# A change to a kernel

A Trainium2 kernel in Tile for eight cores. Each change is traced through the code before it is run; then its result is given, and at the end why.

## The inputs

From the reference program:

~~~python
kernel_name = 'mk_decoder_postln_d1_seqx_r4_af434f'
~~~

The reference program's inputs, by name, type and shape, before any split over the cores:

~~~text
x: bfloat16 [8, 256, 512]
ctx_512: bfloat16 [8, 256, 128]
L0_attn_w_in: bfloat16 [2048, 512]
L0_attn_w_out: bfloat16 [512, 1024]
L0_attn_conv_w: bfloat16 [1024, 1, 4]
L0_attn_conv_b: bfloat16 [1024]
L0_attn_D: bfloat16 [1024]
L0_xattn_Wq: bfloat16 [512, 512]
L0_xattn_Wkv_expand: bfloat16 [1024, 128]
L0_xattn_Wout: bfloat16 [512, 512]
L0_ffn_W_router: bfloat16 [512, 8]
L0_ffn_We_gate: bfloat16 [8, 512, 352]
L0_ffn_We_up: bfloat16 [8, 512, 352]
L0_ffn_We_down: bfloat16 [8, 352, 512]
L0_ffn_Ws_gate: bfloat16 [512, 704]
L0_ffn_Ws_up: bfloat16 [512, 704]
L0_ffn_Ws_down: bfloat16 [704, 512]
~~~

## The kernel

This version passes the check below.

~~~python
import concourse.bass as bass
import concourse.tile as tile
from concourse import mybir
from concourse.masks import make_identity
from concourse.libnrt import PhysicalAddress
from concourse.replica_groups import get_dma_mask_from_physical, logical_to_physical_core_id
BF = mybir.dt.bfloat16
F32 = mybir.dt.float32
ACT = mybir.ActivationFunctionType
ALU = mybir.AluOpType
AX = mybir.AxisListType
NEG = -1.0e30
CAP = 64
def input_shard_spec():
    b = ("core_a", "core_b", "hbm")
    h, ab = "hbm", ("core_a", "core_b")
    return {"x": (b, None, None), "ctx_512": (b, None, None), "L0_attn_w_out": (None, b), "L0_attn_D": (b,),
            "L0_xattn_Wq": (h, ab), "L0_xattn_Wout": (h, ab), "L0_xattn_Wkv_expand": (b, None)}
def weave(*gens):
    live = list(gens)
    while live:
        for g in list(live):
            try:
                next(g)
                yield
            except StopIteration:
                live.remove(g)
def drain(*gens):
    for g in gens:
        for _ in g:
            pass
def kernel(tc, ins, outs):
    nc = tc.nc
    out = outs[0]
    V, S, G, T, D = nc.vector, nc.scalar, nc.gpsimd, nc.tensor, nc.sync
    with tc.sbuf_pool(name="w", bufs=1) as wp, tc.sbuf_pool(name="a", bufs=1) as ap_, \
            tc.sbuf_pool(name="r", bufs=4) as rp, tc.psum_pool(name="ps", bufs=8) as pp:
        def ps(shape, dtype=F32):
            return pp.tile(shape, dtype, name="ps", tag="ps")
        flip = [0]
        def evac(o, i):
            flip[0] ^= 1
            if flip[0]:
                V.tensor_copy(o, i)
            else:
                S.copy(o, i)
        ident = wp.tile([128, 128], BF, name="ident")
        make_identity(nc, ident[:])
        x_sb = ap_.tile([128, 2, 512], BF, name="x_sb")
        D.dma_start(out=x_sb[:], in_=ins["x"][0].rearrange("(t p) c -> p t c", p=128))
        wo_s = wp.tile([128, 4, 128], BF, name="wo_s")
        D.dma_start(out=wo_s[:], in_=ins["L0_attn_w_out"].rearrange("(k p) d -> p k d", p=128))
        wq_s = wp.tile([128, 2, 128], BF, name="wq_s")
        S.dma_start(out=wq_s[:], in_=ins["L0_xattn_Wq"].rearrange("(k p) d -> p k d", p=128))
        wx_s = wp.tile([128, 2, 128], BF, name="wx_s")
        S.dma_start(out=wx_s[:], in_=ins["L0_xattn_Wout"].rearrange("(k p) d -> p k d", p=128))
        wkv_s = wp.tile([128, 128], BF, name="wkv_s")
        S.dma_start(out=wkv_s[:], in_=ins["L0_xattn_Wkv_expand"][:, :])
        dd = wp.tile([128, 1], BF, name="dd")
        G.dma_start(out=dd[:], in_=ins["L0_attn_D"].rearrange("(p k) -> p k", k=1), allow_slow_non_contiguous=True)
        win_n = wp.tile([128, 16, 512], BF, name="win_n", tag="A")
        win_src = ins["L0_attn_w_in"].rearrange("(k p) c -> p k c", p=128)
        for i in range(8):
            (S if i % 2 else D).dma_start(out=win_n[:, 2 * i:2 * i + 2, :], in_=win_src[:, 2 * i:2 * i + 2, :])
        cwr = wp.tile([8, 4 * 128], BF, name="cwr")
        G.dma_start(out=cwr[:], in_=ins["L0_attn_conv_w"].rearrange("(k p) o j -> k (p o j)", p=128))
        cbr = wp.tile([8, 128], BF, name="cbr")
        G.dma_start(out=cbr[:], in_=ins["L0_attn_conv_b"].rearrange("(k p) -> k p", p=128))
        ctx_sb = ap_.tile([128, 2, 128], BF, name="ctx_sb")
        D.dma_start(out=ctx_sb[:], in_=ins["ctx_512"][0].rearrange("(t p) c -> p t c", p=128))
        wr = wp.tile([128, 4, 8], BF, name="wr")
        D.dma_start(out=wr[:], in_=ins["L0_ffn_W_router"].rearrange("(k p) e -> p k e", p=128))
        wsg = wp.tile([128, 4, 704], BF, name="wsg")
        D.dma_start(out=wsg[:], in_=ins["L0_ffn_Ws_gate"].rearrange("(k p) h -> p k h", p=128))
        wsu = wp.tile([128, 4, 704], BF, name="wsu")
        D.dma_start(out=wsu[:], in_=ins["L0_ffn_Ws_up"].rearrange("(k p) h -> p k h", p=128))
        wsd = wp.tile([128, 6, 512], BF, name="wsd")
        V.memset(wsd[0:64, 5, :], 0.0)
        D.dma_start(out=wsd[:, 0:5, :], in_=ins["L0_ffn_Ws_down"][0:640, :].rearrange("(k p) h -> p k h", p=128))
        D.dma_start(out=wsd[64:128, 5, :], in_=ins["L0_ffn_Ws_down"][640:704, :])
        weg = wp.tile([128, 4, 2816], BF, name="weg")
        weu = wp.tile([128, 4, 2816], BF, name="weu")
        wed = wp.tile([128, 8, 3, 512], BF, name="wed", tag="A")
        wed_src = ins["L0_ffn_We_down"]
        for e in range(8):
            D.dma_start(out=weg[:, :, 352 * e:352 * e + 352], in_=ins["L0_ffn_We_gate"][e].rearrange("(k p) h -> p k h", p=128))
            D.dma_start(out=weu[:, :, 352 * e:352 * e + 352], in_=ins["L0_ffn_We_up"][e].rearrange("(k p) h -> p k h", p=128))
        for i in range(2):
            es = slice(4 * i, 4 * i + 4)
            for c in range(2):
                D.dma_start(out=wed[:, es, c, :], in_=wed_src[es, 128 * c:128 * c + 128, :].rearrange("e p c -> p e c"))
            D.dma_start(out=wed[32:128, es, 2, :], in_=wed_src[es, 256:352, :].rearrange("e p c -> p e c"))
        mask = wp.tile([128, 4, 128], BF, name="mask")
        G.memset(mask[:], 0.0)
        G.affine_select(out=mask[:], in_=mask[:], compare_op=ALU.is_ge, fill=NEG, base=0, pattern=[[0, 4], [-1, 128]], channel_multiplier=1)
        tri = wp.tile([128, 128], BF, name="tri")
        G.memset(tri[:], 1.0)
        G.affine_select(out=tri[:], in_=tri[:], compare_op=ALU.is_ge, fill=0.0, base=0, pattern=[[1, 128]], channel_multiplier=-1)
        iota_f = wp.tile([128, CAP], F32, name="iota_f")
        G.iota(iota_f[:], pattern=[[1, CAP]], base=1, channel_multiplier=0, allow_small_or_imprecise_dtypes=True)
        iota = wp.tile([128, CAP], BF, name="iota")
        V.tensor_copy(iota[:], iota_f[:])
        sel4 = wp.tile([128, 4, 128], BF, name="sel4")
        V.tensor_copy(sel4[:, :, :], ident[:, 0:4].unsqueeze(2).broadcast_to([128, 4, 128]))
        for r in range(1, 4):
            V.tensor_copy(sel4[32 * r:32 * r + 32, :, :], ident[32 * r:32 * r + 32, 32 * r:32 * r + 4].unsqueeze(2).broadcast_to([32, 4, 128]))
        mhalf = wp.tile([128, 1], F32, name="mhalf")
        V.memset(mhalf[:], -0.5)
        mine = wp.tile([128, 1152], BF, name="mine")
        every = wp.tile([128, 8, 1152], BF, name="every")
        xT = wp.tile([128, 4, 256], BF, name="xT", tag="XT")
        p = ps([128, 4, 256], BF)
        for t in range(2):
            for c in range(4):
                T.transpose(p[:, c, 128 * t:128 * t + 128], x_sb[:, t, 128 * c:128 * c + 128], ident[:])
        V.tensor_copy(xT[:, 0:2], p[:, 0:2])
        S.copy(xT[:, 2:4], p[:, 2:4])
        p = ps([128, 8, 128], BF)
        p2 = ps([128, 128], BF)
        for c in range(4):
            T.transpose(p[:, c, :], wo_s[:, c, :], ident[:])
        for c in range(2):
            T.transpose(p[:, 4 + c, :], wq_s[:, c, :], ident[:])
            T.transpose(p[:, 6 + c, :], wx_s[:, c, :], ident[:])
        T.transpose(p2[:], wkv_s[:], ident[:])
        V.tensor_scalar(mine[:, 0:512], p[:, 0:4, :].rearrange("p a b -> p (a b)"), dd[:], None, op0=ALU.mult)
        S.copy(mine[:, 512:1024], p[:, 4:8, :].rearrange("p a b -> p (a b)"))
        V.tensor_copy(mine[:, 1024:1152], p2[:])
        with tc.collective(replica_groups=[list(range(8))], shared_outs=[every[:]], sems=1) as cc:
            cc.remote_dma_broadcast_einops(every[:], mine[:], remote_sem=cc.sems[0], repeat="R p f -> S p R f")
            cc.wait_inc(cc.sems[0], 16, acquire=[every[:]])
        cw = wp.tile([128, 5, 8], F32, name="cw")
        p = ps([128, 5, 8], BF)
        for j in range(4):
            T.transpose(p[:, j, :], cwr[:].rearrange("k (p j) -> k p j", j=4)[:, :, j], ident[0:8, 0:8])
        T.transpose(p[:, 4, :], cbr[:], ident[0:8, 0:8])
        V.tensor_copy(cw[:], p[:])
        diag = wp.tile([128, 8, 4, 128], BF, name="diag", tag="DG")
        def mkdiag(dt):
            for k in range(4):
                (V if k < 2 else G).tensor_scalar(diag[:, dt, k, :], ident[:], cw[:, k, dt:dt + 1], None, op0=ALU.mult)
        winT = wp.tile([128, 4, 2048], BF, name="winT", tag="B")
        xi = wp.tile([128, 8, 260], BF, name="xi", tag="XI")
        V.memset(xi[:, :, 0:4], 0.0)
        sg = wp.tile([128, 8, 256], BF, name="sg", tag="SG")
        hT = ap_.tile([128, 8, 256], BF, name="hT")
        def win_T(i):
            p = ps([128, 4, 256], BF)
            for j in range(2):
                for c in range(4):
                    T.transpose(p[:, c, 128 * j:128 * j + 128], win_n[:, 2 * i + j, 128 * c:128 * c + 128], ident[:])
            evac(winT[:, :, 256 * i:256 * i + 256], p[:])
        def inproj(i):
            p = ps([128, 2, 256])
            for j in range(2):
                o = 256 * i + 128 * j
                for c in range(4):
                    T.matmul(p[:, j, :], winT[:, c, o:o + 128], xT[:, c, :], start=(c == 0), stop=(c == 3))
            if i < 4:
                V.tensor_copy(xi[:, 2 * i:2 * i + 2, 4:260], p[:])
            else:
                S.activation(sg[:, 2 * i - 8:2 * i - 6, :], p[:], ACT.Silu)
        def conv(i):
            p = ps([128, 2, 256])
            for j in range(2):
                dt = 2 * i + j
                for k in range(4):
                    T.matmul(p[:, j, :], diag[:, dt, k, :], xi[:, dt, 1 + k:257 + k], start=(k == 0), stop=(k == 3))
            sc = rp.tile([128, 2, 256], BF, name="sc", bufs=2)
            for j in range(2):
                dt = 2 * i + j
                S.activation(sc[:, j, :], p[:, j, :], ACT.Silu, bias=cw[:, 4, dt:dt + 1])
            V.tensor_tensor(hT[:, 2 * i:2 * i + 2, :], sc[:], sg[:, 2 * i:2 * i + 2, :], op=ALU.mult)
        for i in range(8):
            win_T(i)
            mkdiag(i)
            if i:
                inproj(i - 1)
            if i >= 5:
                conv(i - 5)
        inproj(7)
        conv(3)
        ctxT = ap_.tile([128, 256], BF, name="ctxT")
        kT = ap_.tile([128, 4, 256], BF, name="kT")
        va = ap_.tile([128, 2, 16, 33], BF, name="va")
        def ctx_kv():
            p = ps([128, 2, 128], BF)
            for t in range(2):
                T.transpose(p[:, t, :], ctx_sb[:, t, :], ident[:])
            evac(ctxT[:], p[:].rearrange("p a b -> p (a b)"))
            yield
            for i in range(2):
                p = ps([128, 2, 256])
                for j in range(2):
                    T.matmul(p[:, j, :], every[:, 2 * i + j, 1024:1152], ctxT[:], start=True, stop=True)
                evac(kT[:, 2 * i:2 * i + 2, :], p[:])
            V.memset(va[:, :, :, 32:33], 1.0)
            for t in range(2):
                p = ps([128, 16, 32])
                T.matmul(p[:].rearrange("p a b -> p (a b)"), ctxT[:, 128 * t:128 * t + 128], every[:, 4:8, 1024:1152], start=True, stop=True)
                evac(va[:, t, :, 0:32], p[:])
        def ln_stats(v):
            st = rp.tile([128, 6], F32, name="st")
            V.bn_stats(st[:], v)
            mv = rp.tile([128, 2], F32, name="mv")
            V.bn_aggr(mv[:], st[:])
            rs = rp.tile([128, 1], F32, name="rs")
            V.tensor_scalar(rs[:], mv[:, 1:2], 1e-5, None, op0=ALU.add)
            G.tensor_tensor(rs[:], rs[:], mhalf[:], op=ALU.pow)
            return mv, rs
        def layernorm_split(v, hi, lo):
            mv, rs = ln_stats(v)
            V.tensor_scalar(hi, v, mv[:, 0:1], rs[:], op0=ALU.subtract, op1=ALU.mult)
            nb = rp.tile([128, 1], F32, name="nb")
            V.scalar_tensor_tensor(nb[:], mv[:, 0:1], -1.0, rs[:], op0=ALU.mult, op1=ALU.mult)
            y32 = rp.tile([128, 512], F32, name="y32", bufs=2)
            S.activation(y32[:], v, ACT.Identity, bias=nb[:], scale=rs[:])
            G.tensor_tensor(lo, y32[:], hi, op=ALU.subtract)
        def transpose_act(dst, src):
            p = ps([128, 4, 128], BF)
            for c in range(4):
                T.transpose(p[:, c, :], src[:, 128 * c:128 * c + 128], ident[:])
            evac(dst, p[:])
        x1h = ap_.tile([128, 2, 512], BF, name="x1h")
        x1l = ap_.tile([128, 2, 512], BF, name="x1l")
        x1T = ap_.tile([128, 2, 4, 128], BF, name="x1T")
        def outproj(t):
            p = ps([128, 512])
            T.matmul(p[:], ident[:], x_sb[:, t, :], start=True, stop=False)
            for k in range(8):
                T.matmul(p[:], hT[:, k, 128 * t:128 * t + 128], every[:, k, 0:512], start=False, stop=(k == 7))
            layernorm_split(p[:], x1h[:, t, :], x1l[:, t, :])
        outproj(0)
        outproj(1)
        drain(ctx_kv())
        x2h = ap_.tile([128, 2, 512], BF, name="x2h")
        x2l = ap_.tile([128, 2, 512], BF, name="x2l")
        x2T = ap_.tile([128, 2, 4, 128], BF, name="x2T")
        x2lT = wp.tile([128, 2, 4, 128], BF, name="x2lT", tag="XT")
        pT0 = wp.tile([128, 2, 16, 128], BF, name="pT0", tag="DG")
        pT1 = wp.tile([128, 16, 128], BF, name="pT1", tag="C")
        G.memset(wed[0:32, :, 2, :], 0.0)
        isd = 1.0 / (32.0 ** 0.5)
        def attention(t):
            nk = 128 * (t + 1)
            tp = 4 if t == 0 else 2
            transpose_act(x1T[:, t], x1h[:, t, :])
            yield
            qT = rp.tile([128, 4, 128], BF, name="qT", bufs=2)
            p = ps([128, 4, 128])
            for j in range(4):
                for c in range(4):
                    T.matmul(p[:, j, :], every[:, 2 * c + j // 2, 512 + 128 * (j % 2):640 + 128 * (j % 2)], x1T[:, t, c, :], start=(c == 0), stop=(c == 3))
            evac(qT[:], p[:])
            yield
            nm = rp.tile([128, 4, 32], BF, name="nm", bufs=2)
            V.memset(nm[:], 0.0)
            for t0 in range(0, 4, tp):
                banks = [ps([128, tp, nk]) for r in range(4)]
                for r in range(4):
                    T.matmul(banks[r][:, :, nk - 128:nk], ident[:], mask[:, 0:tp, :], start=True, stop=False, skip_group_check=True)
                for j in range(tp):
                    for r in range(4):
                        rr = slice(32 * r, 32 * r + 32)
                        T.matmul(banks[r][:, j, :], qT[rr, t0 + j, :], kT[rr, t0 + j, 0:nk], start=False, stop=(j == tp - 1), skip_group_check=True)
                for r in range(4):
                    V.tensor_reduce(nm[:, r, t0:t0 + tp], banks[r][:], axis=AX.X, op=ALU.max, negate=True)
                yield
            p = ps([128, 128], BF)
            T.transpose(p[:], nm[:].rearrange("p a b -> p (a b)"), ident[:])
            nmT = rp.tile([128, 128], BF, name="nmT", bufs=2)
            V.tensor_copy(nmT[:], p[:])
            pT = [pT0[:, t], pT1[:]][0:t + 1]
            for kt in range(t + 1):
                yield
                ks = slice(128 * kt, 128 * kt + 128)
                banks = [ps([128, 4, 128]) for r in range(4)]
                for j in range(4):
                    for r in range(4):
                        rr = slice(32 * r, 32 * r + 32)
                        T.matmul(banks[r][:, j, :], kT[rr, j, ks], qT[rr, j, :], start=(j == 0), stop=False, skip_group_check=True)
                for j in range(4):
                    for r in range(4):
                        rr = slice(32 * r, 32 * r + 32)
                        T.matmul(banks[r][:, j, :], sel4[rr, j, :], nmT[rr, :], start=False, stop=(j == 3), skip_group_check=True)
                for r in range(4):
                    pr = pT[kt][:, 4 * r:4 * r + 4, :]
                    S.activation(pr, banks[r][:], ACT.Exp, scale=isd)
                    if kt == t:
                        G.affine_select(out=pr, in_=pr, compare_op=ALU.is_ge, fill=0.0, base=0, pattern=[[0, 4], [1, 128]], channel_multiplier=-1)
            yield
            po = [ps([128, 8, 33]), ps([128, 8, 33])]
            for h in range(16):
                r, j = h % 4, h // 4
                for kt in range(t + 1):
                    T.matmul(po[h // 8][:, h % 8, :], pT[kt][:, 4 * r + j, :], va[:, kt, h, :], start=(kt == 0 and h % 8 == 0), stop=(kt == t), skip_group_check=True)
            o_n = rp.tile([128, 16, 32], BF, name="o_n", bufs=2)
            rc = rp.tile([128, 16], F32, name="rc")
            for i, q in enumerate(po):
                V.reciprocal(rc[:, 8 * i:8 * i + 8], q[:, :, 32])
                V.tensor_tensor(o_n[:, 8 * i:8 * i + 8, :], q[:, :, 0:32], rc[:, 8 * i:8 * i + 8].unsqueeze(2).broadcast_to([128, 8, 32]), op=ALU.mult)
            yield
            oT = rp.tile([128, 4, 128], BF, name="oT", bufs=2)
            transpose_act(oT[:], o_n[:].rearrange("p a b -> p (a b)"))
            yield
            p = ps([128, 512])
            T.matmul(p[:], ident[:], x1h[:, t, :], start=True, stop=False)
            T.matmul(p[:], ident[:], x1l[:, t, :], start=False, stop=False)
            for c in range(4):
                T.matmul(p[:], oT[:, c, :], every[:, 2 * c:2 * c + 2, 768:1024], start=False, stop=(c == 3))
            layernorm_split(p[:], x2h[:, t, :], x2l[:, t, :])
            yield
            transpose_act(x2T[:, t], x2h[:, t, :])
            yield
            transpose_act(x2lT[:, t], x2l[:, t, :])
        def router(t, st):
            p = ps([128, 8])
            for c in range(4):
                T.matmul(p[:], x2T[:, t, c, :], wr[:, c, :], start=(c == 0), stop=False)
            for c in range(4):
                T.matmul(p[:], x2lT[:, t, c, :], wr[:, c, :], start=False, stop=(c == 3))
            lg = rp.tile([128, 8], F32, name="lg")
            V.tensor_copy(lg[:], p[:])
            m8 = rp.tile([128, 8], F32, name="m8")
            V.max(m8[:], lg[:])
            mk = rp.tile([128, 8], BF, name="mk")
            V.tensor_scalar(mk[:], lg[:], m8[:, 1:2], None, op0=ALU.is_ge)
            ex = rp.tile([128, 8], F32, name="ex")
            V.tensor_scalar(ex[:], lg[:], m8[:, 0:1], None, op0=ALU.subtract)
            sm = rp.tile([128, 1], F32, name="sm")
            S.activation(ex[:], ex[:], ACT.Exp, accum_out=sm[:])
            yield
            p = ps([128, 8])
            T.matmul(p[:], tri[:], mk[:], start=True, stop=True)
            pos = rp.tile([128, 8], BF, name="pos")
            V.tensor_tensor(pos[:], p[:], mk[:], op=ALU.mult)
            P = rp.tile([128, 8, CAP], BF, name="P", bufs=2)
            V.tensor_tensor(P[:], iota[:].unsqueeze(1).broadcast_to([128, 8, CAP]), pos[:].unsqueeze(2).broadcast_to([128, 8, CAP]), op=ALU.is_equal)
            V.reciprocal(sm[:], sm[:])
            cmb = rp.tile([128, 8], BF, name="cmb")
            V.scalar_tensor_tensor(cmb[:], ex[:], sm[:], mk[:], op0=ALU.mult, op1=ALU.mult)
            Pc = rp.tile([128, 8, CAP], BF, name="Pc", bufs=2)
            G.tensor_tensor(Pc[:], P[:], cmb[:].unsqueeze(2).broadcast_to([128, 8, CAP]), op=ALU.mult)
            st["P"], st["Pc"] = P, Pc
            yield
        def silu_mul(dst, pg, pu, n):
            th = rp.tile([128, n], BF, name="th%d" % n, bufs=2)
            S.activation(th[:], pg, ACT.Tanh, scale=0.5)
            w = rp.tile([128, n], BF, name="w%d" % n, bufs=2)
            V.scalar_tensor_tensor(w[:], th[:], 1.0, pg, op0=ALU.add, op1=ALU.mult)
            V.scalar_tensor_tensor(dst, w[:], 0.5, pu, op0=ALU.mult, op1=ALU.mult)
        def shared(t, st):
            hs = hs_all[:, t]
            st["hs"] = hs
            for g in range(2):
                pg, pu = ps([128, 3, 128]), ps([128, 3, 128])
                for w, p in ((wsg, pg), (wsu, pu)):
                    for j in range(3):
                        o = min(128 * (3 * g + j), 576)
                        for c in range(4):
                            T.matmul(p[:, j, :], w[:, c, o:o + 128], x2T[:, t, c, :], start=(c == 0), stop=(c == 3))
                    yield
                silu_mul(hs[:, 3 * g:3 * g + 3, :].rearrange("p a b -> p (a b)"), pg[:].rearrange("p a b -> p (a b)"), pu[:].rearrange("p a b -> p (a b)"), 384)
        def experts(t, st):
            P, Pc = st["P"], st["Pc"]
            Xg = wp.tile([128, 4, 8 * CAP], BF, name="Xg", tag="SG")
            for c in range(4):
                p = ps([128, 8 * CAP])
                T.matmul(p[:], x2h[:, t, 128 * c:128 * c + 128], P[:].rearrange("p e s -> p (e s)"), start=True, stop=True)
                evac(Xg[:, c, :], p[:])
            yield
            PcT = rp.tile([128, 4, 128], BF, name="PcT", bufs=1)
            transpose_act(PcT[:], Pc[:].rearrange("p e s -> p (e s)"))
            hr = wp.tile([128, 8, 3, CAP], BF, name="hr", tag="Q1")
            for i in range(4):
                pg, pu = ps([128, 2, 3, CAP]), ps([128, 2, 3, CAP])
                for w, p in ((weg, pg), (weu, pu)):
                    for j in range(2):
                        e = 2 * i + j
                        for k in range(3):
                            o = 352 * e + min(128 * k, 224)
                            for c in range(4):
                                T.matmul(p[:, j, k, :], w[:, c, o:o + 128], Xg[:, c, CAP * e:CAP * e + CAP], start=(c == 0), stop=(c == 3))
                    yield
                f = "p a b c -> p (a b c)"
                silu_mul(hr[:, 2 * i:2 * i + 2].rearrange(f), pg[:].rearrange(f), pu[:].rearrange(f), 384)
            Y = wp.tile([128, 4, 512], BF, name="Y", tag="XI")
            for i in range(4):
                p = ps([128, 512])
                for k in range(3):
                    for j in range(2):
                        T.matmul(p[64 * j:64 * j + 64, :], hr[:, 2 * i + j, k, :], wed[:, 2 * i + j, k, :], start=(k == 0), stop=(k == 2), skip_group_check=True)
                evac(Y[:, i, :], p[:])
                yield
            hs = st["hs"]
            p = ps([128, 512])
            T.matmul(p[:], ident[:], x2h[:, t, :], start=True, stop=False)
            for k in range(6):
                T.matmul(p[:], hs[:, k, :], wsd[:, k, :], start=False, stop=False)
            for i in range(4):
                T.matmul(p[:], PcT[:, i, :], Y[:, i, :], start=False, stop=(i == 3))
            mv, rs = ln_stats(p[:])
            y = ap_.tile([128, 512], BF, name="y%d" % t)
            V.tensor_scalar(y[:], p[:], mv[:, 0:1], rs[:], op0=ALU.subtract, op1=ALU.mult)
            st["y"] = y
        def gather_all(t, y):
            ev = wp.tile([128, 8, 512], BF, name="ev%d" % t, tag="B")
            with tc.collective(replica_groups=[list(range(8))], shared_outs=[ev[:]], sems=1) as cc:
                cc.remote_dma_broadcast_einops(ev[:], y[:], remote_sem=cc.sems[0], repeat="R p f -> S p R f")
                cc.wait_inc(cc.sems[0], 16, acquire=[ev[:]])
            for r in range(0, 8, 4):
                (D if r else S).dma_start(out=out[r:r + 4, 128 * t:128 * t + 128, :].rearrange("r p c -> p r c"), in_=ev[:, r:r + 4, :])
        hs_all = wp.tile([128, 2, 6, 128], BF, name="hs", tag="Q2")
        s0, s1 = {}, {}
        def chain(*fs):
            for f in fs:
                yield from f() if callable(f) else f
        def lag(n):
            for _ in range(n):
                yield
        drain(weave(chain(attention(0), weave(router(0, s0), shared(0, s0)), lambda: experts(0, s0)), chain(lag(3), attention(1), router(1, s1))))
        gather_all(0, s0["y"])
        drain(shared(1, s1))
        drain(experts(1, s1))
        gather_all(1, s1["y"])
~~~

## The check

Each version is built for the chip and then run in the instruction-level simulator with its race detector on. The run must end, and the outputs must be finite and agree with the reference within bounds. A version can fail by a data race, a semaphore race, a deadlock, NaN or inf, wrong values, a read of memory that it has not written, or a refusal by the build. The simulator fills memory that was never written with NaN and refuses most reads of bytes that still belong to an earlier tile. Tile gives a tile its slot at its first write; tiles of one tag take their slots in the order in which the code first writes them, while other ready work may be reordered; a deadlock over slots is found when the kernel is built. The race detector takes semaphore waits and drains, with what follows from them, as order. Queue order serves between TensorE's matmuls and transposes, except in the row-tile case below; on another engine it does not order a compute instruction's write after an earlier compute instruction's read, whatever the distance. It also counts as data races, when nothing orders them, two engines on one PSUM bank and 32-partition quadrant, reads included; two matmuls from different row tiles of one tiling mode into one bank and quadrant; and two Pool instructions in which different Q7 cores both read or both write the same 16 partitions, the cores being counted from each operand's start partition. A wait on an engine's compute instruction covers its earlier compute instructions. Most reads of SBUF or PSUM bytes last written under another tensor's name are refused, padding included.

## Change 1, to the kernel above

~~~diff
--- before.py
+++ after.py
@@ -106,7 +106,7 @@
             V.tensor_copy(sel4[32 * r:32 * r + 32, :, :], ident[32 * r:32 * r + 32, 32 * r:32 * r + 4].unsqueeze(2).broadcast_to([32, 4, 128]))
         mhalf = wp.tile([128, 1], F32, name="mhalf")
         V.memset(mhalf[:], -0.5)
-        mine = wp.tile([128, 1152], BF, name="mine")
+        mine = wp.tile([128, 1152], BF, name="mine", tag="Q1")
         every = wp.tile([128, 8, 1152], BF, name="every")
         xT = wp.tile([128, 4, 256], BF, name="xT", tag="XT")
         p = ps([128, 4, 256], BF)
@@ -123,63 +123,75 @@
             T.transpose(p[:, 4 + c, :], wq_s[:, c, :], ident[:])
             T.transpose(p[:, 6 + c, :], wx_s[:, c, :], ident[:])
         T.transpose(p2[:], wkv_s[:], ident[:])
-        V.tensor_scalar(mine[:, 0:512], p[:, 0:4, :].rearrange("p a b -> p (a b)"), dd[:], None, op0=ALU.mult)
+        V.tensor_scalar(mine[:, 0:512], p[:, 0:4, :].rearrange("p a b -> p (a b)"), dd[:], 0.25, op0=ALU.mult, op1=ALU.mult)
         S.copy(mine[:, 512:1024], p[:, 4:8, :].rearrange("p a b -> p (a b)"))
         V.tensor_copy(mine[:, 1024:1152], p2[:])
         with tc.collective(replica_groups=[list(range(8))], shared_outs=[every[:]], sems=1) as cc:
             cc.remote_dma_broadcast_einops(every[:], mine[:], remote_sem=cc.sems[0], repeat="R p f -> S p R f")
             cc.wait_inc(cc.sems[0], 16, acquire=[every[:]])
-        cw = wp.tile([128, 5, 8], F32, name="cw")
-        p = ps([128, 5, 8], BF)
+        cw = wp.tile([128, 4, 8], F32, name="cw")
+        p = ps([128, 4, 8], BF)
         for j in range(4):
             T.transpose(p[:, j, :], cwr[:].rearrange("k (p j) -> k p j", j=4)[:, :, j], ident[0:8, 0:8])
-        T.transpose(p[:, 4, :], cbr[:], ident[0:8, 0:8])
+        selb = wp.tile([8, 8, 128], BF, name="selb", tag="Q2")
+        V.tensor_copy(selb[:], ident[0:8, 0:8].unsqueeze(2).broadcast_to([8, 8, 128]))
         V.tensor_copy(cw[:], p[:])
         diag = wp.tile([128, 8, 4, 128], BF, name="diag", tag="DG")
         def mkdiag(dt):
             for k in range(4):
                 (V if k < 2 else G).tensor_scalar(diag[:, dt, k, :], ident[:], cw[:, k, dt:dt + 1], None, op0=ALU.mult)
         winT = wp.tile([128, 4, 2048], BF, name="winT", tag="B")
-        xi = wp.tile([128, 8, 260], BF, name="xi", tag="XI")
-        V.memset(xi[:, :, 0:4], 0.0)
-        sg = wp.tile([128, 8, 256], BF, name="sg", tag="SG")
-        hT = ap_.tile([128, 8, 256], BF, name="hT")
+        xi = [wp.tile([128, 8, 132], BF, name="xi%d" % t, tag="XI%d" % t) for t in range(2)]
+        V.memset(xi[0][:, :, 0:4], 0.0)
+        hT = [ap_.tile([128, 8, 128], BF, name="hT%d" % t) for t in range(2)]
         def win_T(i):
             p = ps([128, 4, 256], BF)
             for j in range(2):
                 for c in range(4):
                     T.transpose(p[:, c, 128 * j:128 * j + 128], win_n[:, 2 * i + j, 128 * c:128 * c + 128], ident[:])
             evac(winT[:, :, 256 * i:256 * i + 256], p[:])
-        def inproj(i):
-            p = ps([128, 2, 256])
-            for j in range(2):
-                o = 256 * i + 128 * j
-                for c in range(4):
-                    T.matmul(p[:, j, :], winT[:, c, o:o + 128], xT[:, c, :], start=(c == 0), stop=(c == 3))
-            if i < 4:
-                V.tensor_copy(xi[:, 2 * i:2 * i + 2, 4:260], p[:])
-            else:
-                S.activation(sg[:, 2 * i - 8:2 * i - 6, :], p[:], ACT.Silu)
-        def conv(i):
-            p = ps([128, 2, 256])
-            for j in range(2):
-                dt = 2 * i + j
-                for k in range(4):
-                    T.matmul(p[:, j, :], diag[:, dt, k, :], xi[:, dt, 1 + k:257 + k], start=(k == 0), stop=(k == 3))
-            sc = rp.tile([128, 2, 256], BF, name="sc", bufs=2)
-            for j in range(2):
-                dt = 2 * i + j
-                S.activation(sc[:, j, :], p[:, j, :], ACT.Silu, bias=cw[:, 4, dt:dt + 1])
-            V.tensor_tensor(hT[:, 2 * i:2 * i + 2, :], sc[:], sg[:, 2 * i:2 * i + 2, :], op=ALU.mult)
-        for i in range(8):
-            win_T(i)
-            mkdiag(i)
-            if i:
-                inproj(i - 1)
-            if i >= 5:
-                conv(i - 5)
-        inproj(7)
-        conv(3)
+        def glu1(z):
+            th = rp.tile([128, 512], F32, name="th", tag="th", bufs=2)
+            S.activation(th[:], z, ACT.Tanh, scale=0.5)
+            w = rp.tile([128, 512], BF, name="w", tag="w", bufs=4)
+            V.scalar_tensor_tensor(w[:], th[:], 1.0, z, op0=ALU.add, op1=ALU.mult)
+            return w
+        def mixer(t):
+            ts_ = slice(128 * t, 128 * t + 128)
+            sg = []
+            for g in (0, 1, 2, 3):
+                p = ps([128, 4, 128])
+                for j in range(4):
+                    if t == 0 and j % 2 == 0:
+                        win_T(2 * g + j // 2)
+                        mkdiag(2 * g + j // 2)
+                        yield
+                for j in range(4):
+                    o = 512 * g + 128 * j
+                    for c in range(4):
+                        T.matmul(p[:, j, :], winT[:, c, o:o + 128], xT[:, c, ts_], start=(c == 0), stop=(c == 3))
+                if g < 2:
+                    evac(xi[t][:, 4 * g:4 * g + 4, 4:132], p[:])
+                    if t == 0:
+                        G.tensor_copy(xi[1][:, 4 * g:4 * g + 4, 0:4], xi[0][:, 4 * g:4 * g + 4, 128:132])
+                else:
+                    sg.append(glu1(p[:].rearrange("p a b -> p (a b)")))
+                yield
+            for g in range(2):
+                p = ps([128, 4, 128])
+                T.matmul(p[:], cbr[:], selb[:, 4 * g:4 * g + 4, :], start=True, stop=False, skip_group_check=True)
+                for j in range(4):
+                    for k in range(4):
+                        T.matmul(p[:, j, :], diag[:, 4 * g + j, k, :], xi[t][:, 4 * g + j, 1 + k:129 + k], start=False, stop=(k == 3), skip_group_check=True)
+                sc = glu1(p[:].rearrange("p a b -> p (a b)"))
+                V.tensor_tensor(hT[t][:, 4 * g:4 * g + 4, :].rearrange("p a b -> p (a b)"), sc[:], sg[g][:], op=ALU.mult)
+                yield
+            p = ps([128, 512])
+            T.matmul(p[:], ident[:], x_sb[:, t, :], start=True, stop=False)
+            for k in range(8):
+                T.matmul(p[:], hT[t][:, k, :], every[:, k, 0:512], start=False, stop=(k == 7))
+            layernorm_split(p[:], x1h[:, t, :], x1l[:, t, :])
+            yield
         ctxT = ap_.tile([128, 256], BF, name="ctxT")
         kT = ap_.tile([128, 4, 256], BF, name="kT")
         va = ap_.tile([128, 2, 16, 33], BF, name="va")
@@ -224,21 +236,12 @@
         x1h = ap_.tile([128, 2, 512], BF, name="x1h")
         x1l = ap_.tile([128, 2, 512], BF, name="x1l")
         x1T = ap_.tile([128, 2, 4, 128], BF, name="x1T")
-        def outproj(t):
-            p = ps([128, 512])
-            T.matmul(p[:], ident[:], x_sb[:, t, :], start=True, stop=False)
-            for k in range(8):
-                T.matmul(p[:], hT[:, k, 128 * t:128 * t + 128], every[:, k, 0:512], start=False, stop=(k == 7))
-            layernorm_split(p[:], x1h[:, t, :], x1l[:, t, :])
-        outproj(0)
-        outproj(1)
-        drain(ctx_kv())
         x2h = ap_.tile([128, 2, 512], BF, name="x2h")
         x2l = ap_.tile([128, 2, 512], BF, name="x2l")
         x2T = ap_.tile([128, 2, 4, 128], BF, name="x2T")
         x2lT = wp.tile([128, 2, 4, 128], BF, name="x2lT", tag="XT")
-        pT0 = wp.tile([128, 2, 16, 128], BF, name="pT0", tag="DG")
-        pT1 = wp.tile([128, 16, 128], BF, name="pT1", tag="C")
+        pTb = wp.tile([128, 2, 16, 128], BF, name="pTb", tag="DG")
+        pTa = wp.tile([128, 16, 128], BF, name="pTa", tag="C")
         G.memset(wed[0:32, :, 2, :], 0.0)
         isd = 1.0 / (32.0 ** 0.5)
         def attention(t):
@@ -270,7 +273,7 @@
             T.transpose(p[:], nm[:].rearrange("p a b -> p (a b)"), ident[:])
             nmT = rp.tile([128, 128], BF, name="nmT", bufs=2)
             V.tensor_copy(nmT[:], p[:])
-            pT = [pT0[:, t], pT1[:]][0:t + 1]
+            pT = [pTa[:]] if t == 0 else [pTb[:, 0], pTb[:, 1]]
             for kt in range(t + 1):
                 yield
                 ks = slice(128 * kt, 128 * kt + 128)
@@ -344,9 +347,9 @@
             st["P"], st["Pc"] = P, Pc
             yield
         def silu_mul(dst, pg, pu, n):
-            th = rp.tile([128, n], BF, name="th%d" % n, bufs=2)
+            th = rp.tile([128, n], F32, name="th", tag="th", bufs=2)
             S.activation(th[:], pg, ACT.Tanh, scale=0.5)
-            w = rp.tile([128, n], BF, name="w%d" % n, bufs=2)
+            w = rp.tile([128, n], BF, name="w", tag="w", bufs=4)
             V.scalar_tensor_tensor(w[:], th[:], 1.0, pg, op0=ALU.add, op1=ALU.mult)
             V.scalar_tensor_tensor(dst, w[:], 0.5, pu, op0=ALU.mult, op1=ALU.mult)
         def shared(t, st):
@@ -384,7 +387,7 @@
                     yield
                 f = "p a b c -> p (a b c)"
                 silu_mul(hr[:, 2 * i:2 * i + 2].rearrange(f), pg[:].rearrange(f), pu[:].rearrange(f), 384)
-            Y = wp.tile([128, 4, 512], BF, name="Y", tag="XI")
+            Y = wp.tile([128, 4, 512], BF, name="Y", tag="XI0")
             for i in range(4):
                 p = ps([128, 512])
                 for k in range(3):
@@ -418,7 +421,9 @@
         def lag(n):
             for _ in range(n):
                 yield
-        drain(weave(chain(attention(0), weave(router(0, s0), shared(0, s0)), lambda: experts(0, s0)), chain(lag(3), attention(1), router(1, s1))))
+        drain(mixer(0))
+        drain(weave(chain(ctx_kv(), attention(0), weave(router(0, s0), shared(0, s0)), lambda: experts(0, s0)),
+                    chain(mixer(1), attention(1), router(1, s1))))
         gather_all(0, s0["y"])
         drain(shared(1, s1))
         drain(experts(1, s1))
~~~

### Trace

1. The hunks in order.
 - `mine` joins tag Q1 with `hr`.
 - The `mine[:, 0:512]` scaling gains a second multiply by 0.25.
 - `cw` and its PSUM tile lose the bias row. `selb` [8,8,128] is added in tag Q2 with `hs`.
 - `xi` becomes two tiles of 132 columns (XI0, XI1). `hT` becomes two tiles and `sg` becomes `w` tiles.
 - `inproj`, `conv` and `outproj` become the generator `mixer(t)`. `glu1` replaces Silu.
 - `pT0`/`pT1` become `pTb` (DG) and `pTa` (C), and `pT` is reselected.
 - `th` is F32 with 2 buffers and `w` has 4. Each is one tag shared by `glu1` and `silu_mul`.
 - `Y` moves to XI0. The final drains are rewoven.

2. Are the values kept? `glu1` gives (1+tanh(z/2))·z = 2·silu(z). `hT` multiplies `sc` and `sg`, so it is 4 times the old product. The factor 0.25, an exact power of two, sits in `mine[:, 0:512]`, which only the output projection reads through `every[:, k, 0:512]`. The bf16 pointer `dd` beside an immediate is legal: the Trainium skill (the scalar operands page) makes an immediate fp32 whatever the other scalar's dtype. Values agree.

3. Is the bias right? The stationary operand `cbr` is [8,128] and the moving operand `selb[:, 4g:4g+4, :]` is [8,4,128], with selb[k,e,s]=1 only at k=e. The output at [p,j,s] is cbr[4g+j,p], the channel bias. That matmul has `start=True` over all 512 fp32 columns, which is one bank, and sets every bit. The sixteen convolution matmuls have `start=False` and therefore add. Is it a row-tile conflict, with K=8 then K=128? Only the single bias matmul uses a small row tile in that bank; the rest use the full array, so no two different row tiles of one mode meet there.

4. Is the convolution indexed correctly? Token s of a half sits in column 4+s. Tap k reads columns 1+k to 128+k, so tap 3 reads tokens 0..127 and tap 0 reads tokens -3..124. For t=0, columns 0:4 are memset. For t=1, `G.tensor_copy(xi[1][..., 0:4], xi[0][..., 128:132])` brings tokens 124..127, for g=0 and g=1, before any t=1 convolution. All 132 columns of both tiles have a writer; column 0 is unread by the taps. Both operands are SBUF, which Pool can reach.

5. Do win_T and mkdiag cover everything? For t=0, g runs 0..3 and j=0,2 call index 2g and 2g+1: 0,1 | 2,3 | 4,5 | 6,7. Group g reads winT columns 512g..512g+511, written by exactly those two. Diagonals 0..7 all exist before the convolution loop. The outer `p` is created before win_T but first written after it, so it holds no bank meanwhile.

6. Can `G.memset(wed[0:32...])`, now printed before `mixer(0)`, lock? The slot of `wed` needs win_n's release, thus all eight win_T. Those transposes and their evacuations run on TensorE, VectorE and ScalarE. The in-projection matmuls between them need winT and xT and are evacuated by V or S. Nothing on the path to win_T(7) waits for GpSimd work printed after that memset: mkdiag's Pool half and the xi copy feed only the convolutions, which follow. Even Pool stalled at the memset would be released.

7. Are shared tags first written after the earlier tile's last read in code order? Chain two spends seven steps in `mixer(1)`: four in-projections, two convolutions, one out-projection. Chain one has ctx_kv's yield, then attention(0): x1T, qT, scores, the kt yield, the probabilities, the division, oT, LN, x2T, x2lT; x2lT falls around step eleven.
 - XT: xT is last read at mixer(1) step four, before x2lT.
 - Q2: selb is last read at step six; `hs` is written after attention(0).
 - DG: diag is last read at step six; pTb belongs to attention(1), later in the same chain.
 - B: winT is done long before ev0. XI0: xi0 is read only in mixer(0) and Y comes in experts(0).
 None is reversed, so no slot waits on work behind it.

8. Can `w` starve? mixer(0) writes sg0, sg1, sc0, sc1: four tiles, four slots. All are freed by the two hT products. mixer(1) repeats this before shared(0) first asks for one. Each later silu_mul releases its tile at once. `th` with two buffers is consumed by the next V instruction.

9. PSUM in the weave: mixer(1) takes and consumes each bank within one step. shared holds `pg` over its yields while attention(1) takes four banks per step. Those are read by earlier-printed Exp or reduce work, so they return without needing `pu`. Eight slots suffice from a free pool.

10. Is `mine`'s slot safely reused by `hr`? The broadcast reads `mine`, an access that Tile tracks, and `hr` is first written in experts(0). That write also follows the arrival of `every` on this core, though arrival alone says nothing about this core's sends to others. The closing order is the tracked read of the broadcast.

11. Space, in bytes, since growth is net 2784.
 - wp: 2592 up to dd, A 24576, cwr/cbr/wr 1344, wsg+wsu 11264, wsd 6144, weg+weu 45056, mask to mhalf 2720, Q1 3072, every 18432, XT 2048, cw 128, DG 8192, B 16384, XI0+XI1 6208, SG 4096, C 4096, Q2 3072 = 159424.
 - ap_: 25664.
 - rp: with th 4096 and w 4096, 26240.
 Total 211328, against 208 KiB = 212992 in the Trainium skill's SBUF page. It fits by 1664; the page's figure is approximate.

12. Probabilities: for t=0 pTa is written and read whole. For t=1 `pTb[:, 0]` and `pTb[:, 1]` serve kt=0,1, with the causal select only on kt=1. The halves no longer share a tile, and each read follows its own Exp.

13. Forecast: no fault is found. The riskiest access is x2lT's write over xT (and hs over selb) while mixer(1) is woven in. It closes by `chain(mixer(1), attention(1), ...)` finishing those reads several steps earlier in code. The remaining doubts are the 1664-byte margin and the reuse of `mine`. A pass is expected.

Verdict before the run: it passes the check (chance of passing: 82 in 100).

### Result

The version passed the check.

## Why change 1 passed

A near version read memory that it had not written, or went out of bounds:

~~~text
concourse.bass_interp.WorkerFailure: Worker process crashed during simulation: 1 (exit code 1), 2 (exit code 1), 3 (exit code 1), 4 (exit code 1), 5 (exit code 1), 6 (exit code 1), 7 (exit code 1), 8 (exit code 1)
Worker 1 raised RuntimeError: Attempt to read data for sbuf tensor kT_242 (id: 42) accessed memory that's uninitialized
(The other workers' errors are in this exception's `raised`, and on stderr.)
~~~

From that version to this one:

~~~diff
--- before.py
+++ after.py
@@ -423,6 +423,6 @@
                 yield
         drain(mixer(0))
-        drain(weave(chain(attention(0), weave(router(0, s0), shared(0, s0)), lambda: experts(0, s0)),
-                    chain(weave(mixer(1), ctx_kv()), attention(1), router(1, s1))))
+        drain(weave(chain(ctx_kv(), attention(0), weave(router(0, s0), shared(0, s0)), lambda: experts(0, s0)),
+                    chain(mixer(1), attention(1), router(1, s1))))
         gather_all(0, s0["y"])
         drain(shared(1, s1))
~~~

The pass rests on the placement of `ctx_kv()`. That generator alone writes `kT` and `va`. Previously `drain(ctx_kv())` ran before the attention; change 1 removes it.

In the near version, chain one starts with `attention(0)`, while `weave(mixer(1), ctx_kv())` sits in chain two. The outer `weave` alternates. Chain one's third step issues the score matmuls reading `kT[rr, t0 + j, 0:nk]`. By then chain two has made two steps: `mixer(1)`'s first group, and `ctx_kv` up to its only `yield`, which fills `ctxT` alone. The two `kT` evacuations come in chain two's fourth step. The read is therefore issued before any write, so no earlier write exists for it to depend on. The message, "sbuf tensor kT_242 ... uninitialized", names that tensor. It does not name the instruction, but the score matmuls are the only reads of `kT` issued before its write: the probability matmuls come in chain one's fifth step.

In this version `chain(ctx_kv(), attention(0), ...)` finishes `ctx_kv` in step two, before the first score matmul in step four. `va` is complete by then too. `attention(1)` follows seven `mixer(1)` steps, so its reads also come later. The deciding rule, from the check's text and the message, is that memory must be written before it is read; here the order in which the code issues the two decides that.

On a chip. No chip run of this version is shown, and a pass in the simulator leaves that open.

The trace in hindsight. The forecast was right, but the trace passed over the real risk: step 7 counts "ctx_kv's yield" as a step and never asks who writes `kT` and `va` before the score matmuls. Step 13 names `x2lT`'s write as the riskiest access, whereas the near run broke on `kT`. Step 7's "None is reversed" holds for the tags that it lists; tag A, which step 6 treats, is reversed, since the code writes `wed` before `win_T` reads `win_n`.

Recounted: `x2lT` falls in chain one's step eleven and `xT`'s last read in `mixer(1)`'s step four. Space is 159424 + 25664 + 26240 = 211328, 1664 below 212992.

The build settles the space doubt. The run shows no race on `mine`.

To carry over. When a producer generator moves from a plain drain into a weave, count the weave's steps by hand and check that each buffer it fills is written before the other chain's first read.
